# A change to a kernel

A Trainium2 kernel in raw Bass. Each change is traced through the code before it is run; then its result is given, and at the end why.

## The inputs

From the reference program:

~~~python
kernel_name = 'mk_adj_preln_d4_adj_r2_9d6167'
~~~

The reference program's inputs, by name, type and shape:

~~~text
x: float32 [4096, 128]
adj: float32 [4096, 4096]
L0_gnn_t: float32 [1]
L0_gnn_alpha: float32 [1]
L0_gnn_W: float32 [128, 128]
L0_gnn_b: float32 [128]
L1_gnn_ff0_w: float32 [2, 128, 128]
L1_gnn_ff1_w: float32 [2, 128, 128]
L1_gnn_attn_w: float32 [2, 256]
L1_gnn_g1: float32 [128]
L1_gnn_b1: float32 [128]
L1_gnn_g2: float32 [128]
L1_gnn_b2: float32 [128]
L2_gnn_cmt_weight: float32 [4096]
L2_gnn_W: float32 [128, 128]
L2_gnn_a: float32 [256]
~~~

## The kernel

This version passes the check below. Parts that the changes do not touch are left out, as marked.

~~~python
from contextlib import ExitStack
import concourse.bass as bass
from concourse import mybir
P = 128
ALU = mybir.AluOpType
ACT = mybir.ActivationFunctionType
F32 = mybir.dt.float32
U8 = mybir.dt.uint8
AX_X = mybir.AxisListType.X
EPS = 1e-5
class Steps:
    def __init__(self, eng, sem):
        self.eng, self.sem, self.done, self.extra = eng, sem, 0, None
    def mark(self, ins):
        ins.then_inc(self.sem, 1)
        self.done += 1
    def wait(self):
        self.eng.wait_ge(self.sem, self.done if self.extra is None else self.extra + self.done)
    def then(self, ins):
        self.mark(ins)
        self.wait()
    def enter(self, turn, per_turn):
        self.start, self.per_turn, self.extra = self.done, per_turn, turn * per_turn
    def leave(self, turns):
        assert self.done - self.start == self.per_turn, (self.done - self.start, self.per_turn)
        self.done, self.extra = self.start + self.per_turn * turns, None
def graph_layers(nc, x, adj, adj_t, diag, alpha, w0_t, bias0, ff0, ff0_t, ff1_t, attn, g1, b1, g2, b2,
                 w2, w2_t, a2, out, inputs1):
    N, D = x.shape
    T = N // P
    Q = 4
    S = T // Q
    QC = S * P
    DW = D + 1
    PW = D + 4
    HEADS = 2
# ... lines 37 to 43 stand in the diff
    with ExitStack() as ctx:
        def sb(name, shape, dt=F32):
            return ctx.enter_context(nc.sbuf_tensor(name, shape, dt))
        def sem(name):
            return ctx.enter_context(nc.semaphore(name))
        mask = sb("mask", [P, T * N], U8)
        X = sb("X", [P, T, D])
        G = sb("G", [P, 2, T, DW])
        ring = sb("ring", [P, 5, QC])
        U = sb("U", [P, S * DW])
        V = sb("V", [P, S, D])
        ident = sb("ident", [P, P])
        ff1T = sb("ff1T", [P, HEADS, D])
# ... lines 57 to 68 left out
        inv = sb("inv", [P, S])
        zero = sb("zero", [P, S])
        dsub = sb("dsub", [P, T])
        R = ring[:, 0, :]
        E = [ring[:, 1 + i, :] for i in range(EB)]
        spare = ring[:, 4, :]
        w0T = spare[:, 0:D]
        bias0_b = spare[:, D:2 * D]
        proj1 = spare[:, 2 * D:2 * D + PW]
        o = 2 * D + PW
        ff0T1 = spare[:, o:o + D]
        ff0raw = [spare[:, o + (1 + h) * D:o + (2 + h) * D] for h in range(HEADS)]
        w2raw = spare[:, o + 3 * D:o + 4 * D]
        proj2 = spare[:, o + D:o + 2 * D + 2]
# ... lines 83 to 88 stand in the diff
        twice, apart, squares = [parts[:, i, :] for i in range(3)]
        attnc = cols[:, 10:16]
        qv = cols[:, 16:22]
        hpart = [cols[:, 22 + c:23 + c] for c in range(2)]
        hmean = cols[:, 24:25]
# ... lines 94 to 96 left out
        acc = ctx.enter_context(nc.psum_tensor("acc", [P, NB, BANK], F32))
        turn = ctx.enter_context(nc.psum_tensor("turn", [P, 2 * BANK], F32))
        mix = ctx.enter_context(nc.psum_tensor("mix", [P, NB, BANK], F32))
# ... lines 100 to 103 left out
        rank = {1: score1[:, :, 0], 2: score1[:, :, 1], 3: score2[:, :, 0]}
        row = {1: score1[:, :, 2], 2: score1[:, :, 3], 3: score2[:, :, 1]}
        EARLY = T - S
        early_top = {1: 1, 3: 4}
        late_top = {1: 2, 2: 3, 3: 5}
        kept_rows = {1: 2, 2: 6, 3: 11}
        fixes = {1: 1, 3: 2}
        x_first, rest_normal = sem("x_first"), sem("rest_normal")
        x_loaded = [sem(f"x_loaded{q}") for q in range(Q)]
        w0_loaded, weights_loaded, w2_loaded = sem("w0_loaded"), sem("weights_loaded"), sem("w2_loaded")
        saved, back, stored = sem("saved"), sem("back"), sem("stored")
# ... lines 115 to 120 stand in the diff
        f2_var, f2_dev, f2_scale, f2_in = sem("f2_var"), sem("f2_dev"), sem("f2_scale"), sem("f2_in")
        f_turned, f_wide, f_projected, f_placed = sem("f_turned"), sem("f_wide"), sem("f_projected"), sem("f_placed")
        top_placed, top_spread, bias_made, row_shifted = sem("top_placed"), sem("top_spread"), sem("bias_made"), sem("row_shifted")
        rq_shifted, fix_made = sem("rq_shifted"), sem("fix_made")
        v_made, w_made, r_made = sem("v_made"), sem("w_made"), sem("r_made")
        g_scaled = [sem(f"g_scaled{part}") for part in range(Q)]
        half_summed, mean_ready, mean_spread, mean_kept = sem("half_summed"), sem("mean_ready"), sem("mean_spread"), sem("mean_kept")
        fall_made, fold_made, fixed_v, fixed_w = sem("fall_made"), sem("fold_made"), sem("fixed_v"), sem("fixed_w")
        acc_paused = [sem(f"acc_paused{b}") for b in range(NB - 1)]
        acc_scaled = sem("acc_scaled")
        rq_ready, rows_spread, rows_kept = sem("rq_ready"), sem("rows_spread"), sem("rows_kept")
        mask_made, slot_used, e_made, e_used, deep_used = sem("mask_made"), sem("slot_used"), sem("e_made"), sem("e_used"), sem("deep_used")
        acc_summed = [sem(f"acc_summed{b}") for b in range(NB)]
        acc_taken = sem("acc_taken")
        own_made = sem("own_made")
        inv_ready, divided = sem("inv_ready"), sem("divided")
        post_done = sem("post_done")
        n_var, n_dev, n_scale, n_norm = sem("n_var"), sem("n_dev"), sem("n_scale"), sem("n_norm")
        n_turned, n_wide, ff_done, exp_made, half_made = sem("n_turned"), sem("n_wide"), sem("ff_done"), sem("exp_made"), sem("half_made")
        elu_made, input_made = sem("elu_made"), sem("input_made")
        block = ctx.enter_context(nc.Block())
        def fixed(v):
            return isinstance(v, int)
        def span(t, start, n):
            return t[:, start:start + n] if fixed(start) else t[:, bass.ds(start, n)]
        def blocks(t, q, n=S, at=0):
# ... lines 147 to 152 stand in the diff
                    steps.enter(q - first if first else q, per_turn)
                body(q)
            if steps:
                steps.leave(last + 1 - first)
        def wait(eng, signal, count):
            if not fixed(count) or count > 0:
                eng.wait_ge(signal, count)
        @block.sync
# ... lines 161 to 181 stand in the diff
            layer0(0, range(2))
            load_x(S, S, x_loaded[1])
# ... lines 184 to 200 stand in the diff
            def bring_back(q):
                if fixed(q):
                    sp.wait_ge(post_done, 2 * Q)
                else:
                    sp.wait_ge(f_turned, q + 3 * Q)
                sp.dma_start(V[:, :, :].rearrange("p s d -> p (s d)"), span(inputs1, q * QC, QC)).then_inc(back, 16)
            bring_back(0)
            quarters(sp, 1, Q - 1, bring_back)
            sp.wait_ge(e_made, 3 * Q * T)
            layer3(0)
            quarters(sp, 1, Q - 1, layer3)
            for b in range(NB):
                sp.wait_ge(last_made, b + 1)
                some = slice(3 * b, 3 * b + width(b))
                sp.dma_start(out.rearrange("(t p) d -> p t d", p=P)[:, (Q - 1) * S:, :][:, some, :], V[:, some, :])\
                    .then_inc(stored, 16)
            sp.wait_ge(stored, 16 * (Q - 1 + NB))
        @block.gpsimd
        def _(pool):
            nc.gpsimd.memset(ident[:, :], 0.0).then_inc(ident_zero, 1)
# ... lines 221 to 230 stand in the diff
                    if k == 0 and s % 3 == 0:
                        wait(pe, acc_taken, n * NB - NB + b + 1 if not (fixed(n) and n == 0) else 0)
                    mm = pe.matmul(acc[:, b, (s % 3) * DW:(s % 3) * DW + DW], lhs[:, s * P:(s + 1) * P], g,
                                   start=(k == 0 and s % 3 == 0), stop=(k == T - 1), skip_group_check=True)
                    if k == T - 1 and (s % 3 == 2 or s == S - 1):
                        mm.then_inc(acc_summed[b], 1)
                    elif s == S - 1:
                        mm.then_inc(done, 1)
                    elif fix and k == EARLY - 1 and s % 3 == 2:
                        mm.then_inc(acc_paused[b], 1)
            def spread(col, dst):
                return pe.transpose(dst, col.broadcast_to([P, P]), ident[:, :])
# ... lines 243 to 246 left out
            def summed(q):
                def turned():
                    pe.wait_ge(own_made, q + 1)
                    for s in range(S):
                        mm = pe.transpose(turn[:, s * P:(s + 1) * P], U3[:, s, 0:D], ident[:, :])
                    mm.then_inc(f_turned, 1)
                def project():
# ... lines 254 to 260 left out
            def feed(p, at, weights, wide, spreads, posts):
                def turned():
# ... lines 263 to 265 left out
                def project():
                    pe.wait_ge(f_wide, at + 1)
                    if fixed(p) and p == 2 * Q:
                        pe.wait_ge(bias_made, late_top[2])
                    wait(pe, f_placed, at)
# ... lines 271 to 277 left out
            def post1(j, spreads, feeds):
                def turned():
# ... lines 280 to 282 left out
                def apply(h):
                    pe.wait_ge(n_wide, j + 1)
                    pe.wait_ge(f_placed, feeds)
                    for s in range(S):
                        mm = pe.matmul(mixed[:, s * P:(s + 1) * P], U[:, s * P:(s + 1) * P], ff1T[:, h, :],
                                       start=True, stop=True, skip_group_check=True)
                    mm.then_inc(ff_done, 1)
                return turned, apply
            def spread_top(i):
                pe.wait_ge(top_placed, i)
                spread(top, one).then_inc(top_spread, 1)
            def spread_rows(m, feeds=0):
                wait(pe, f_wide, feeds)
                pe.wait_ge(rq_ready, m + 1)
                wait(pe, rows_kept, m)
                for s in range(S):
                    mm = spread(rq[:, s:s + 1], turn[:, s * P:(s + 1) * P])
                mm.then_inc(rows_spread, 1)
            def run(h, q, hooks):
# ... lines 302 to 314 stand in the diff
                            pe.wait_ge(f_norm, 4 * Q + k // S + 1)
                        lhs, used = stream3[:, k % DEEP, :], deep_used
                    else:
                        pe.wait_ge(e_made, (n - Q) * T + k + 1)
                        if fixed(q) and q == 0 and k % S == 0:
                            if h == 2:
                                pe.wait_ge(f_placed, 2 * Q + k // S + 1)
                            else:
                                pe.wait_ge(g_scaled[k // S], fixes[h])
                        lhs, used = E[k % EB], e_used
                        if k == 0 and h != 2 and not (fixed(q) and q == 0):
                            pe.wait_ge(fixed_v, fixes[h])
                    products(n, k, lhs, G[:, h % 2, k, :], used, fixes[h] if h in fixes and fixed(q) and q == 0 else 0)
                    if k in hooks:
                        hooks[k]()
# ... lines 330 to 332 left out
            def scores_behind_projections():
                pe.wait_ge(weights_loaded, 16 * WEIGHTS)
                for h, raw in enumerate(ff0raw + [w2raw]):
                    mm = pe.matmul(one[:, 2 * h:2 * h + 2], raw, attnc[:, 2 * h:2 * h + 2], start=True, stop=True,
                                   skip_group_check=True)
                mm.then_inc(qv_summed, 1)
            run(0, 0, {28: scores_behind_projections})
# ... lines 340 to 350 stand in the diff
                turned, project = feed(q + 2 * Q, q + 2 * Q, ff0T1, D, m, q + Q)
                if first:
                    sum_turned, sum_project = summed(Q - 1)
                    own = feed(2 * Q - 1, 2 * Q - 1, proj1, PW, 1, Q)
                    hooks = {3: sum_turned, 5: sum_project,
                             18: own[0], 19: own[1], 20: lambda: spread_top(late_top[1]), 22: lambda: spread_rows(1),
                             25: lambda: spread_top(late_top[2]), 26: turned, 28: lambda: spread_rows(m, 2 * Q + 1), 29: project}
                else:
                    rows_turned, apply = post1(q - 1, m, q + 2 * Q)
                    hooks = {12: rows_turned, 14: lambda: apply(0), 23: turned, 26: project, 27: lambda: spread_rows(m, q + 2 * Q + 1)}
                run(1, q, hooks)
            stage1(0)
            quarters(pe, 1, Q - 1, stage1)
            def stage2(q):
                m = q + kept_rows[2]
                first = fixed(q) and q == 0
                rows_turned, apply = post1(q - 1 + Q, m, 3 * Q if first else q - 1 + 3 * Q)
                hooks = {11: rows_turned, 12: lambda: apply(0 if first else 1)} if not first else {11: rows_turned, 13: lambda: apply(0)}
                if not first:
                    turned, project = feed(q - 1 + 3 * Q, q - 1 + 3 * Q, proj2, D + 2, m, q + 2 * Q)
                    hooks.update({25: turned, 26 if fixed(q) else 29: project})
                if fixed(q) and q == Q - 1:
                    hooks[27] = lambda: spread_top(early_top[3])
                    hooks[29] = lambda: spread_rows(m)
                else:
                    hooks[27] = lambda: spread_rows(m, 0 if first else q + 3 * Q)
                run(2, q, hooks)
            stage2(0)
            pe.wait_ge(qv2_placed, 1)
            quarters(pe, 1, Q - 2, stage2)
# ... lines 381 to 387 left out
            turned, project = feed(4 * Q - 1, 4 * Q - 1, proj2, D + 2, kept_rows[3] - 1, 3 * Q)
            run(3, 0, {8: rows_turned, 9: lambda: apply(1), 18: turned, 19: project,
                       20: lambda: spread_top(late_top[3]), 21: lambda: spread_rows(kept_rows[3] - 1), 26: spread_mean,
                       28: lambda: spread_rows(kept_rows[3])})
            def stage3(q):
                run(3, q, {28: lambda: spread_rows(q + kept_rows[3])})
# ... lines 394 to 400 stand in the diff
                act.copy(seen, ident[:, 0:1])
            def ready(func):
                act.activation(warm[func], ident[:, 0:1], func)
            def normalise(dst, src, mul, add, func, done, n=S):
                for s in range(n):
                    ins = act.activation(dst(s), src(s), func, bias=add(s), scale=mul(s))
                if done is not None:
                    ins.then_inc(done, 1)
# ... lines 409 to 412 left out
            def deviation(got, n, done):
                act.wait_ge(got, n)
                act.activation(dev[:, :], var[:, :], ACT.Sqrt).then_inc(done, 1)
            def widen(got, n, done, scale_=None, bias_=None, halves=None):
                act.wait_ge(got, n)
                for c in range(2):
                    src, dst = turn[:, c * BANK:(c + 1) * BANK], U[:, c * BANK:(c + 1) * BANK]
                    if halves is not None:
                        ins = act.activation(dst, src, ACT.Identity, accum_out=hpart[c])
# ... lines 422 to 425 left out
                ins.then_inc(done, 1)
            def feed(h, p, q, between=(), ahead=None):
# ... lines 428 to 452 left out
                at = 2 * q + 1 if h == 1 else p
                if h in (1, 2):
                    widen(f_turned, at + 1, f_wide, g1c, b1c)
                else:
                    wait(act, half_summed, 0 if fixed(q) and q == 0 else q * 1)
# ... lines 458 to 460 left out
                act.wait_ge(f_projected, at + 1)
# ... lines 462 to 477 left out
            def early_exponentials(h):
                s_ = SLOPE[h]
                act.wait_ge(bias_made, early_top[h])
                act.activation(G[:, h % 2, 0:EARLY, D], rank[h][:, 0:EARLY], ACT.Exp, bias=vbias, scale=s_).then_inc(v_made, 1)
                act.activation(rank[h][:, 0:EARLY], rank[h][:, 0:EARLY], ACT.Exp, bias=wbias, scale=1.0 - s_).then_inc(w_made, 1)
                act.wait_ge(rq_shifted, fixes[h])
                act.activation(rq[:, :], rq[:, :], ACT.Exp, scale=-(1.0 - s_)).then_inc(rq_ready, 1)
            def exponentials(h):
# ... lines 486 to 488 left out
                act.activation(G[:, h % 2, lo:T, D], rank[h][:, lo:T], ACT.Exp, bias=vbias, scale=s_).then_inc(v_made, 1)
                act.activation(rank[h][:, lo:T], rank[h][:, lo:T], ACT.Exp, bias=wbias, scale=1.0 - s_).then_inc(w_made, 1)
# ... lines 491 to 503 left out
            def scale_g(h, part):
                act.wait_ge(v_made, early_top[h])
                for j in range(part * S, (part + 1) * S):
                    g = G[:, h % 2, j, :]
                    ins = act.activation(g[:, 0:D], g[:, 0:D], ACT.Copy, scale=g[:, D:D + 1])
                ins.then_inc(g_scaled[part], 1)
            def put_right(h):
                act.wait_ge(fix_made, fixes[h])
                act.activation(rank[h][:, 0:EARLY], rank[h][:, 0:EARLY], ACT.Copy, scale=wfix).then_inc(fixed_w, 1)
# ... lines 513 to 522 left out
            def rows_out():
                act.copy(R[:, 0:BANK], turn[:, 0:BANK])
                act.copy(R[:, BANK:2 * BANK], turn[:, BANK:2 * BANK]).then_inc(rows_kept, 1)
# ... lines 526 to 538 left out
            def layer_input(q):
# ... lines 540 to 544 left out
                act.dma_start(span(inputs1, q * QC, QC), V[:, :, :].rearrange("p s d -> p (s d)")).then_inc(saved, 16)
            def take(n, share=None):
                wait(act, post_done, n)
                for b in range(NB):
                    w = width(b) * DW
                    act.wait_ge(acc_summed[b], n + 1)
                    dst, src = U[:, b * 3 * DW:b * 3 * DW + w], acc[:, b, 0:w]
# ... lines 552 to 556 left out
            def post1(h, q, beside=()):
# ... lines 558 to 564 left out
                if h == 0:
                    act.wait_ge(saved, 16 * (q + 1) if fixed(q) else q * 16 + 16)
# ... lines 567 to 574 left out
                if h == 0:
                    act.wait_ge(elu_made, q + 1)
                    act.activation(V[:, :, :], V[:, :, :], ACT.Copy, bias=-1.0, scale=1.0 / HEADS).then_inc(half_made, 1)
# ... lines 578 to 586 left out
            def post0(q):
                take(q, alphac)
                ready(ACT.Sqrt)
                widen(f_turned, 2 * q + 1, f_wide)
            def stage0(q):
                post0(q - 1)
                act.wait_ge(post_done, q)
                feed(1, q - 1 + Q, q - 1)
            act.wait_ge(weights_loaded, 16 * WEIGHTS)
            act.wait_ge(qv_placed, 1)
            quarters(act, 1, Q - 1, stage0)
# ... lines 598 to 603 stand in the diff
            act.wait_ge(post_done, Q)
            feed(1, 2 * Q - 1, Q - 1, [lambda: ready(ACT.Exp)])
            late_rows(1)
            next_columns(1, 1)
            feed(2, 2 * Q, 0, [lambda: layer_input(0), lambda: rows_copy(1, 1)],
# ... lines 609 to 613 left out
            quarters(act, 1, Q - 2, lambda q: stage1(q, (1, q + 1)))
# ... lines 615 to 647 left out
            quarters(act, 1, Q - 2, stage3)
            stage3(Q - 1, rows=False)
            stage3(Q, rows=False)
            def store(q):
                take(q + 4 * Q)
                act.wait_ge(post_done, q + 4 * Q + 1)
                act.dma_start(span(out.rearrange("(t p) d -> p t d", p=P), q * S, S), V[:, :, :]).then_inc(stored, 16)
            quarters(act, 0, Q - 2, store)
            take(5 * Q - 1)
# ... lines 657 to 663 stand in the diff
            def wide(t):
                return t[:, :].unsqueeze(2).broadcast_to([P, S, D])
            def statistics(src, made):
                def half():
                    for s in range(S // 2):
                        dve.bn_stats(stats[:, s, :], src(s))
                def rest():
                    for s in range(S // 2, S):
                        ins = dve.bn_stats(stats[:, s, :], src(s))
                    st.then(ins)
                    dve.tensor_tensor(twice, stats[:, :, 1], stats[:, :, 4], ALU.add)
                    dve.tensor_tensor(apart, stats[:, :, 1], stats[:, :, 4], ALU.subtract)
                    st.then(dve.tensor_tensor(squares, stats[:, :, 2], stats[:, :, 5], ALU.add))
                    dve.tensor_scalar(mean[:, :], twice, 0.5, None, ALU.mult)
                    dve.tensor_tensor(apart, apart, apart, ALU.mult)
                    st.then(dve.tensor_scalar(squares, squares, 1.0 / D, EPS, ALU.mult, ALU.add))
                    dve.scalar_tensor_tensor(var[:, :], apart, 0.25, squares, ALU.mult, ALU.add).then_inc(made, 1)
                return [half, rest]
            def scales(got, n, done, keep=None):
                dve.wait_ge(got, n)
                st.then(dve.reciprocal(scale[:, :], dev[:, :]))
# ... lines 685 to 687 left out
                ins = dve.scalar_tensor_tensor(shift[:, :], mean[:, :], -1.0, scale[:, :], ALU.mult, ALU.mult)
# ... lines 689 to 691 left out
                ins.then_inc(done, 1)
            def feed(h, p, q):
# ... lines 694 to 701 left out
                def halves():
                    dve.wait_ge(f_wide, p + 1)
                    wait(dve, half_summed, 0 if fixed(q) and q == 0 else q * 1)
                    dve.scalar_tensor_tensor(hmean, hpart[0], hpart[1], hmean, ALU.add, ALU.add).then_inc(half_summed, 1)
# ... lines 706 to 714 left out
            def early_of(h):
                def first():
                    dve.wait_ge(f_placed, 2 * Q - 2 if h == 1 else 4 * Q - 1)
                    dve.reduce_max(top, rank[h][:, 0:EARLY], AX_X).then_inc(top_placed, 1)
                def second():
# ... lines 720 to 725 left out
                    dve.tensor_scalar(rq[:, :], row[h][:, 0:S], first_top, 0.0, ALU.add, ALU.max).then_inc(rq_shifted, 1)
                return [first, second]
            def biases(h, largest):
                dve.tensor_scalar(vbias, largest, -SLOPE[h], None, ALU.mult)
                dve.tensor_scalar(wbias, largest, -(1.0 - SLOPE[h]), None, ALU.mult).then_inc(bias_made, 1)
            def top_of(h):
                late = h in fixes
                def first():
                    dve.wait_ge(f_placed, 2 * Q if h < 3 else 4 * Q)
                    dve.reduce_max(top, rank[h][:, EARLY if late else 0:T], AX_X).then_inc(top_placed, 1)
                def second():
# ... lines 737 to 753 left out
                    dve.tensor_scalar(row[h], row[h], bigc, 0.0, ALU.add, ALU.max).then_inc(row_shifted, 1)
                return [first, second]
            def scale_sums(h):
                dve.wait_ge(fold_made, fixes[h])
                for b in range(NB):
# ... lines 759 to 765 left out
                    dve.tensor_tensor(sums, sums, f, ALU.mult).then_inc(acc_scaled, 1)
            def scale_g(h, part):
                if part == 0:
                    dve.wait_ge(v_made, early_top[h])
                elif part == Q - 1:
                    dve.wait_ge(v_made, late_top[h])
                gp = G[:, h % 2, part * S:(part + 1) * S, :]
                v = gp[:, :, D:D + 1].broadcast_to([P, S, D])
                dve.tensor_tensor(gp[:, :, 0:D], gp[:, :, 0:D], v, ALU.mult).then_inc(g_scaled[part], 1)
            def run(h, q, hooks):
                m = q + (h - 1) * Q
                early = fixed(q) and q == 0 and h in fixes
                dve.wait_ge(rows_kept, q + kept_rows[h] - (1 if early else 0))
                if early:
                    dve.wait_ge(w_made, early_top[h])
                elif fixed(q) and q == 0:
                    dve.wait_ge(w_made, late_top[h])
                elif h in fixes:
                    dve.wait_ge(fixed_w, fixes[h])
                for k in range(T):
                    if early and k == EARLY:
                        dve.wait_ge(rows_kept, kept_rows[h])
                        dve.wait_ge(w_made, late_top[h])
# ... lines 789 to 794 stand in the diff
                            dve.wait_ge(acc_summed[NB - 1], Q)
                    elif k == 0:
# ... lines 797 to 808 stand in the diff
            for i in range(2):
                dve.memset(G[:, i, :, D], 1.0)
            st.mark(dve.memset(hmean, 0.0))
            own = [feed(0, p, p) for p in range(Q)]
# ... lines 813 to 818 left out
            for s in range(S // 2, S):
                ins = dve.tensor_scalar(G[:, 0, s, 0:D], X[:, s, :], scale[:, s:s + 1], shift[:, s:s + 1], ALU.mult, ALU.add)
            st.then(ins)
            dve.tensor_scalar(G[:, 0, S // 2:S, 0:D], G[:, 0, S // 2:S, 0:D], 0.0, None, ALU.max).then_inc(rest_normal, 1)
# ... lines 823 to 831 stand in the diff
            def prepare():
                dve.wait_ge(weights_loaded, 16 * WEIGHTS)
                dve.tensor_scalar(restc, alphac, -1.0, 1.0, ALU.mult, ALU.add)
                st.mark(dve.tensor_scalar(dsub[:, :], dsub[:, :], 0.0, -1.0, ALU.is_gt, ALU.add))
                dve.wait_ge(qv_summed, 1)
                st.then(dve.tensor_copy(qv, one[:, 0:6]))
                for c, i in enumerate((1, 3, 0, 2)):
                    ins = dve.tensor_copy(proj1[:, D + c:D + c + 1], qv[:, i:i + 1])
                ins.then_inc(qv_placed, 1)
            masks(0, at([0, 1, 2, 6, 7, 9, 14, 15, 17], own_feed(1) + own_feed(2) + own_feed(3)))
            prepare()
            dve.wait_ge(consts_made, 1)
# ... lines 844 to 858 stand in the diff
                    for s in range(S):
                        ins = dve.scalar_tensor_tensor(V[:, s, :], mixed3[:, s, :], inv[:, s:s + 1], bias0_b,
                                                       ALU.mult, ALU.add)
                    ins.then_inc(f_placed, 1)
                def add():
                    dve.wait_ge(f_placed, 2 * q + 1)
                    dve.scalar_tensor_tensor(blocks(X, q), V3, 0.0, blocks(X, q), ALU.max, ALU.add)\
                        .then_inc(post_done, 1)
                    dve.wait_ge(post_done, q + 1)
                def self_loops():
                    dve.wait_ge(mask_made, (q + 1) * T)
                    for s in range(S):
                        ins = dve.tensor_tensor(diagonal(q, s), diagonal(q, s), ident[:, :], ALU.max)
                    st.mark(ins)
# ... lines 873 to 882 stand in the diff
                def divisors():
                    dve.wait_ge(acc_taken, (n + 1) * NB)
                    st.mark(dve.reciprocal(inv[:, :], Ud))
                def residual():
# ... lines 887 to 891 left out
                    for s in range(S):
                        ins = dve.scalar_tensor_tensor(U3[:, s, 0:D], U3[:, s, 0:D], inv[:, s:s + 1], V[:, s, :], ALU.mult, ALU.add)
                    st.then(ins)
# ... lines 895 to 900 left out
                def elu():
                    dve.wait_ge(exp_made, j + 1)
                    ins = dve.scalar_tensor_tensor(V3, V3, 1.0, mixed3, ALU.min, ALU.add)
                    if h == 0:
                        ins.then_inc(elu_made, 1)
                    else:
                        st.mark(ins)
                def add():
                    if h == 0:
                        dve.wait_ge(half_made, q + 1)
                        ins = dve.tensor_tensor(blocks(X, q), blocks(X, q), V3, ALU.add)
                    else:
                        st.wait()
                        ins = dve.scalar_tensor_tensor(blocks(X, q), V3, 1.0 / HEADS, blocks(X, q), ALU.mult, ALU.add)
                    ins.then_inc(post_done, 1)
                    dve.wait_ge(post_done, n + 1)
                def own_pattern():
                    dve.wait_ge(e_made, (n - Q + 1) * T)
                    for s in range(S):
                        ins = dve.scalar_tensor_tensor(diagonal(q, s), ident[:, :], blocks(dsub, q, 1, s),
                                                       diagonal(q, s), ALU.mult, ALU.add)
                    st.mark(ins)
                steps = [divisors, residual] + statistics(lambda s: U3[:, s, 0:D], n_var) + [scal, elu, add]
                return steps if h == 0 else steps + [own_pattern]
            def late_steps(h):
# ... lines 926 to 932 stand in the diff
            dve.wait_ge(w2_loaded, 16)
            dve.tensor_copy(proj2[:, D:D + 1], qv[:, 5:6])
            dve.tensor_copy(proj2[:, D + 1:D + 2], qv[:, 4:5]).then_inc(qv2_placed, 1)
            def stage2(q, more={}):
                run(2, q, at([1, 4, 6, 8, 10, 16, 18, 13, 19, 21, 23, 28],
                             post1(1, q - 1) + feed(3, q - 1 + 3 * Q, q - 1)) | more)
            quarters(dve, 1, Q - 2, stage2, st, STAGE2)
            stage2(Q - 1, dict(zip((29, 30), early_of(3))))
            scale_g(3, 0)
            def mean_of_all():
                dve.wait_ge(half_summed, Q)
                dve.tensor_scalar(hmean, hmean, 1.0 / N, None, ALU.mult).then_inc(mean_ready, 1)
# ... lines 945 to 948 left out
            run(3, 0, at([1, 2, 3, 5, 7, 12, 13, 14, 16, 18, 21, 22, 23, 24, 25, 27, 29],
                         last[:-1] + feed(3, 4 * Q - 1, Q - 1) + late_steps(3) + [mean_of_all, keep_mean]
                         + [lambda: st.mark(dve.memset(G[:, 0, :, D], 1.0)) or last[-1]()]))
            def post2(q):
                def divisors():
                    dve.wait_ge(acc_taken, (q + 3 * Q + 1) * NB)
                    st.then(dve.tensor_scalar(zero[:, :], Ud, 0.0, None, ALU.is_equal))
                    st.then(dve.tensor_tensor(inv[:, :], Ud, zero[:, :], ALU.add))
                    dve.reciprocal(inv[:, :], inv[:, :]).then_inc(inv_ready, 1)
# ... lines 958 to 960 left out
                def add():
# ... lines 962 to 967 left out
            quarters(dve, 1, Q - 2, stage3, st, STAGE3)
# ... lines 969 to 971 left out
            def post3(q):
                dve.wait_ge(acc_taken, (q + 4 * Q + 1) * NB)
                st.then(dve.tensor_scalar(zero[:, :], Ud, 0.0, None, ALU.is_equal))
                st.then(dve.tensor_tensor(inv[:, :], Ud, zero[:, :], ALU.add))
                st.then(dve.reciprocal(inv[:, :], inv[:, :]))
                st.then(dve.tensor_scalar(zero[:, :], zero[:, :], -1.0, 1.0, ALU.mult, ALU.add))
                st.then(dve.tensor_tensor(inv[:, :], inv[:, :], zero[:, :], ALU.mult))
                if not fixed(q):
                    dve.wait_ge(stored, q * 16)
                for s in range(S):
                    ins = dve.scalar_tensor_tensor(V[:, s, :], U3[:, s, 0:D], inv[:, s:s + 1], blocks(X, q, 1, s)[:, 0, :],
                                                   ALU.mult, ALU.add)
                ins.then_inc(post_done, 1)
            post3(0)
            quarters(dve, 1, Q - 2, post3, st, 5)
            dve.wait_ge(stored, (Q - 1) * 16)
            for b in range(NB):
# ... lines 989 to 999 stand in the diff
                ins.then_inc(last_made, 1)
def kernel(**inputs):
    import numpy as np
    import concourse.bacc as bacc
# ... lines 1004 to 1006 left out
    given = {
        "x": g["x"], "adj": g["adj"], "adj_t": g["adj"].T, "diag": g["adj"].diagonal().reshape(-1, P).T,
        "alpha": g["L0_gnn_alpha"],
        "w0_t": g["L0_gnn_W"].T, "bias0": g["L0_gnn_b"],
        "ff0": g["L1_gnn_ff0_w"], "ff0_t": g["L1_gnn_ff0_w"].transpose(0, 2, 1),
        "ff1_t": g["L1_gnn_ff1_w"].transpose(0, 2, 1), "attn": g["L1_gnn_attn_w"].reshape(4, P).T,
        "g1": g["L1_gnn_g1"], "b1": g["L1_gnn_b1"], "g2": g["L1_gnn_g2"], "b2": g["L1_gnn_b2"],
        "w2": g["L2_gnn_W"], "w2_t": g["L2_gnn_W"].T, "a2": g["L2_gnn_a"].reshape(2, P).T,
# ... lines 1015 to 1025 left out
~~~

## The check

Each version is built for the chip and then run in the instruction-level simulator with its race detector on. The run must end, and the outputs must be finite and agree with the reference within bounds. A version can fail by a data race, a semaphore race, a deadlock, NaN or inf, wrong values, a read of memory that it has not written, or a refusal by the build. The simulator fills memory that was never written with NaN and refuses most reads of bytes that still belong to an earlier tile.

## Change 1, to the kernel above

~~~diff
--- before.py
+++ after.py
@@ -37,7 +37,9 @@
     BANK = 512
     NB = (S + 2) // 3
     STREAM = 4
-    DEEP = 8
+    FIRST = 8
+    DEEP = 32
+    LATE = 2
     EB = 3
     WEIGHTS = 15
     WARM = 38
@@ -83,6 +85,7 @@
         mean2 = spare[:, o + 2 * D + 2:o + 3 * D + 2]
         fold, later = [spare[:, o + 4 * D + i * S:o + 4 * D + (i + 1) * S] for i in range(2)]
         stream3 = mask[:, 0:DEEP * QC * 4].bitcast(F32).rearrange("p (s c) -> p s c", c=QC)
+        stream0 = mask[:, (Q - 1) * T * QC:].bitcast(F32).rearrange("p (s c) -> p s c", c=QC)
         U3 = U[:, :].rearrange("p (s d) -> p s d", d=DW)
         flat = U[:, 0:S * D]
         g1c, b1c, g2c, b2c, alphac, restc, top, bigc, wbias, vbias = [cols[:, i:i + 1] for i in range(10)]
@@ -115,6 +118,7 @@
         last_made = sem("last_made")
         slot_loaded = [sem(f"slot_loaded{i}") for i in range(STREAM)]
         deep_loaded = [sem(f"deep_loaded{i}") for i in range(DEEP)]
+        first_loaded = [sem(f"first_loaded{i}") for i in range(FIRST)]
         consts_made, ident_zero, dve_step = sem("consts_made"), sem("ident_zero"), sem("dve_step")
         qv_summed, qv_placed, qv2_placed = sem("qv_summed"), sem("qv_placed"), sem("qv2_placed")
         f_var, f_dev, f_scale, f_norm = sem("f_var"), sem("f_dev"), sem("f_scale"), sem("f_norm")
@@ -147,6 +151,14 @@
             return span(t, q * S + at, n)
         def width(b):
             return min(3, S - 3 * b)
+        def last_of(q):
+            return fixed(q) and q == Q - 1
+        def tile0(q, k):
+            return ring[:, k % STREAM, :] if last_of(q) else stream0[:, k % FIRST, :]
+        def loaded0(q, k):
+            if last_of(q):
+                return slot_loaded[k % STREAM], (k // STREAM + 1) * 16
+            return first_loaded[k % FIRST], (q * (T // FIRST) + k // FIRST + 1) * 16
         def quarters(eng, first, last, body, steps=None, per_turn=0):
             with eng.Fori(first, last + 1) as q:
                 if steps:
@@ -161,21 +173,27 @@
         def _(sp):
             def load_x(t, n, loaded):
                 sp.dma_start(X[:, t:t + n, :], x[t * P:(t + n) * P, :].rearrange("(s p) d -> p s d", p=P)).then_inc(loaded, 16)
-            def stream(src, slots, loaded, used, h, q, some=range(T)):
-                L = len(loaded)
+            def layer0(q, some=range(T)):
+                L = STREAM if last_of(q) else FIRST
                 for k in some:
                     if k >= L:
-                        sp.wait_ge(used, q * (T - 1) + k - L + 1)
-                    elif not fixed(q) and k == L - 1:
-                        sp.wait_ge(acc_summed[NB - 1], q + h * Q)
-                    elif not fixed(q):
-                        sp.wait_ge(used, q * (T - 1) + k - L + 2)
-                    sp.dma_start(slots(k % L), span(src[k * P:(k + 1) * P, :], q * QC, QC))\
-                        .then_inc(loaded[k % L], 16)
-            def layer0(q, some=range(T)):
-                stream(adj_t, lambda s: ring[:, s, :], slot_loaded, slot_used, 0, q, some)
+                        sp.wait_ge(slot_used, q * (T - 1) + k - L + 1)
+                        sp.wait_ge(mask_made, q * T + k - L + 1)
+                    elif 0 < q < Q - 1:
+                        if k == L - 1:
+                            sp.wait_ge(acc_summed[NB - 1], q)
+                        else:
+                            sp.wait_ge(slot_used, q * (T - 1) + k - L + 2)
+                        sp.wait_ge(mask_made, q * T + k - L + 1)
+                    sp.dma_start(tile0(q, k), span(adj_t[k * P:(k + 1) * P, :], q * QC, QC)).then_inc(loaded0(q, k)[0], 16)
             def layer3(q):
-                stream(adj, lambda s: stream3[:, s, :], deep_loaded, deep_used, 4, q)
+                for k in range(T):
+                    if not fixed(q):
+                        if k == T - 1:
+                            sp.wait_ge(acc_summed[NB - 1], q + 4 * Q)
+                        else:
+                            sp.wait_ge(deep_used, (q - 1) * (T - 1) + k + 1)
+                    sp.dma_start(stream3[:, k, :], span(adj[k * P:(k + 1) * P, :], q * QC, QC)).then_inc(deep_loaded[k], 16)
             load_x(0, S // 2, x_first)
             load_x(S // 2, S // 2, x_loaded[0])
             sp.dma_start(w0T, w0_t).then_inc(w0_loaded, 16)
@@ -184,17 +202,9 @@
             layer0(0, range(2, STREAM))
             load_x(2 * S, S, x_loaded[2])
             load_x(3 * S, S, x_loaded[3])
-            loads = [(bias0_b, bias0.partition_broadcast(P)), (alphac, alpha.partition_broadcast(P)),
-                     (w2raw, w2_t), (attnc[:, 0:4], attn), (attnc[:, 4:6], a2), (dsub[:, :], diag),
-                     (proj1[:, 0:D], ff0_t[0]), (ff0T1, ff0_t[1])]
-            loads += [(ff0raw[h], ff0[h]) for h in range(HEADS)]
-            loads += [(c, v.rearrange("(c o) -> c o", o=1)) for c, v in ((g1c, g1), (b1c, b1), (g2c, g2), (b2c, b2))]
-            loads += [(ff1T[:, :, :], ff1_t.rearrange("h c o -> c h o"))]
-            assert len(loads) == WEIGHTS
-            for dst, src in loads:
-                sp.dma_start(dst, src).then_inc(weights_loaded, 16)
             layer0(0, range(STREAM, T))
-            quarters(sp, 1, Q - 1, layer0)
+            for q in range(1, Q):
+                layer0(q)
             sp.wait_ge(qv_summed, 1)
             sp.dma_start(proj2[:, 0:D], w2).then_inc(w2_loaded, 16)
             sp.wait_ge(saved, 16 * Q)
@@ -221,10 +231,19 @@
             pool.wait_ge(ident_zero, 1)
             nc.gpsimd.affine_select(out=ident[:, :], in_=ident[:, :], compare_op=ALU.not_equal, fill=1.0,
                                     base=0, pattern=[[-1, P]], channel_multiplier=1).then_inc(consts_made, 1)
+            loads = [(bias0_b, bias0.partition_broadcast(P)), (alphac, alpha.partition_broadcast(P)),
+                     (w2raw, w2_t), (attnc[:, 0:4], attn), (attnc[:, 4:6], a2), (dsub[:, :], diag),
+                     (proj1[:, 0:D], ff0_t[0]), (ff0T1, ff0_t[1])]
+            loads += [(ff0raw[h], ff0[h]) for h in range(HEADS)]
+            loads += [(c, v.rearrange("(c o) -> c o", o=1)) for c, v in ((g1c, g1), (b1c, b1), (g2c, g2), (b2c, b2))]
+            loads += [(ff1T[:, :, :], ff1_t.rearrange("h c o -> c h o"))]
+            assert len(loads) == WEIGHTS
+            for dst, src in loads:
+                pool.dma_start(dst, src).then_inc(weights_loaded, 16)
         @block.tensor
         def _(pe):
-            def products(n, k, lhs, g, done, fix):
-                for s in range(S):
+            def products(n, k, lhs, g, done, fix, some=range(S)):
+                for s in some:
                     b = s // 3
                     if fix and k == EARLY and s % 3 == 0:
                         pe.wait_ge(acc_scaled, fix * NB - NB + b + 1)
@@ -302,13 +321,12 @@
                 n = q + h * Q
                 for k in range(T):
                     if h == 0:
-                        pe.wait_ge(slot_loaded[k % STREAM], (q * (T // STREAM) + k // STREAM + 1) * 16)
-                        pe.wait_ge(mask_made, q * T + k + 1)
+                        pe.wait_ge(*loaded0(q, k))
                         if fixed(q) and q == 0 and k % S == 0:
                             pe.wait_ge(f_norm, k // S + 1)
                         if fixed(q) and q == 0 and k == S // 2:
                             pe.wait_ge(rest_normal, 1)
-                        lhs, used = ring[:, k % STREAM, :], slot_used
+                        lhs, used = tile0(q, k), slot_used
                     elif h == 4:
                         pe.wait_ge(deep_loaded[k % DEEP], (q * (T // DEEP) + k // DEEP + 1) * 16)
                         if fixed(q) and q == 0 and k % S == 0:
@@ -340,11 +358,11 @@
             def stage0(q, more={}):
                 sum_turned, sum_project = summed(q - 1)
                 turned, project = feed(Q + q - 1, 2 * q - 1, proj1, PW, 0, q)
-                run(0, q, {3: sum_turned, 5: sum_project, 21: turned, 24: project} | more)
+                run(0, q, {3: sum_turned, 5: sum_project, 19: turned, 22: project} | more)
             pe.wait_ge(w0_loaded, 16)
             pe.wait_ge(qv_placed, 1)
             quarters(pe, 1, Q - 2, stage0)
-            stage0(Q - 1, {27: lambda: spread_top(early_top[1]), 30: lambda: spread_rows(0)})
+            stage0(Q - 1, {25: lambda: spread_top(early_top[1]), 28: lambda: spread_rows(0)})
             def stage1(q):
                 m = q + kept_rows[1]
                 first = fixed(q) and q == 0
@@ -394,7 +412,11 @@
             quarters(pe, 1, Q - 2, stage3)
             run(3, Q - 1, {})
             run(4, 0, {})
-            quarters(pe, 1, Q - 1, lambda q: run(4, q, {}))
+            quarters(pe, 1, Q - 2, lambda q: run(4, q, {}))
+            for some in (range(3 * LATE), range(3 * LATE, S)):
+                for k in range(T):
+                    pe.wait_ge(deep_loaded[k], Q * 16)
+                    products(5 * Q - 1, k, stream3[:, k, :], G[:, 0, k, :], deep_used, 0, some)
         @block.scalar
         def _(act):
             def settle():
@@ -598,6 +620,7 @@
             early_exponentials(1)
             act.wait_ge(rows_spread, 1)
             act.wait_ge(slot_used, (Q - 1) * (T - 1) + T - STREAM + 1)
+            act.wait_ge(mask_made, (Q - 1) * T + T - STREAM + 1)
             rows_out()
             post0(Q - 1)
             scale_g(1, 2)
@@ -657,7 +680,7 @@
         @block.vector
         def _(dve):
             st = Steps(dve, dve_step)
-            STAGE0, STAGE1, STAGE2, STAGE3 = 19, 6, 12, 7
+            STAGE0, STAGE1, STAGE2, STAGE3 = 17, 6, 12, 7
             V3 = V[:, :, :]
             Uf = U3[:, :, 0:D]
             Ud = U3[:, :, D]
@@ -789,6 +812,8 @@
                     if k >= EB:
                         dve.wait_ge(e_used, m * (T - 1) + k - EB + 1)
                     elif fixed(q) and m == 0:
+                        if k == 0:
+                            dve.wait_ge(mask_made, Q * T)
                         if k < EB - 1:
                             dve.wait_ge(slot_used, Q * (T - 1) - 1 + k)
                         else:
@@ -797,12 +822,12 @@
                         wait(dve, e_used, m * (T - 1))
                     elif k == 1:
                         dve.wait_ge(acc_summed[NB - 1], m + Q)
-                    dve.scalar_tensor_tensor(E[k % EB], R, rank[h][:, k:k + 1], span(mask, q * QC + k * N, QC),
+                    dve.scalar_tensor_tensor(E[k % EB], R, rank[h][:, k:k + 1], span(mask, (q * T + k) * QC, QC),
                                              ALU.max, ALU.mult).then_inc(e_made, 1)
                     if k in hooks:
                         hooks[k]()
             def diagonal(q, s):
-                return span(mask, q * (S * (N + P)) + s * (N + P), P)
+                return span(mask, q * ((T + S) * QC) + s * (QC + P), P)
             def at(ks, steps):
                 assert len(ks) == len(steps)
                 return dict(zip(ks, steps))
@@ -823,9 +848,12 @@
             def own_feed(q):
                 return [lambda: (dve.wait_ge(x_loaded[q], 16), own[q][0]())] + own[q][1:]
             def masks(q, hooks):
+                if fixed(q) and q == Q - 1:
+                    dve.wait_ge(acc_summed[NB - 1], Q - 1)
+                    dve.wait_ge(mask_made, (Q - 1) * T)
                 for k in range(T):
-                    dve.wait_ge(slot_loaded[k % STREAM], (q * (T // STREAM) + k // STREAM + 1) * 16)
-                    dve.tensor_scalar(span(mask, q * QC + k * N, QC), ring[:, k % STREAM, :], 0.0, None,
+                    dve.wait_ge(*loaded0(q, k))
+                    dve.tensor_scalar(span(mask, (q * T + k) * QC, QC), tile0(q, k), 0.0, None,
                                       ALU.is_gt).then_inc(mask_made, 1)
                     if k in hooks:
                         hooks[k]()
@@ -844,15 +872,13 @@
             def post0(q):
                 def own_part():
                     dve.wait_ge(acc_taken, (q + 1) * NB)
+                    st.then(dve.tensor_scalar(inv[:, :], Ud, restc, None, ALU.add))
                     dve.scalar_tensor_tensor(Uf, blocks(G[:, 0, :, :], q)[:, :, 0:D], restc, Uf, ALU.mult, ALU.add)\
                         .then_inc(own_made, 1)
                 def divisors():
-                    st.then(dve.tensor_scalar(inv[:, :], Ud, restc, None, ALU.add))
-                    st.then(dve.tensor_scalar(zero[:, :], inv[:, :], 0.0, None, ALU.is_equal))
-                    st.then(dve.tensor_tensor(inv[:, :], inv[:, :], zero[:, :], ALU.add))
-                    st.mark(dve.reciprocal(inv[:, :], inv[:, :]))
-                    st.then(dve.tensor_scalar(zero[:, :], zero[:, :], -1.0, 1.0, ALU.mult, ALU.add))
-                    st.mark(dve.tensor_tensor(inv[:, :], inv[:, :], zero[:, :], ALU.mult))
+                    st.then(dve.scalar_tensor_tensor(zero[:, :], inv[:, :], 0.0, inv[:, :], ALU.is_equal, ALU.add))
+                    st.then(dve.reciprocal(zero[:, :], zero[:, :]))
+                    st.mark(dve.scalar_tensor_tensor(inv[:, :], inv[:, :], 0.0, zero[:, :], ALU.not_equal, ALU.mult))
                 def bias():
                     dve.wait_ge(f_projected, 2 * q + 1)
                     st.wait()
@@ -873,10 +899,10 @@
                 return [own_part, divisors, bias, add, self_loops]
             def stage0(q, more={}):
                 post, fed = post0(q - 1), feed(1, q - 1 + Q, q - 1)
-                masks(q, at([1, 2, 7, 8, 20, 9, 10, 12, 14, 15, 17], post + fed) | more)
+                masks(q, at([1, 2, 6, 7, 18, 8, 9, 10, 12, 13, 15], post + fed) | more)
             quarters(dve, 1, Q - 2, stage0, st, STAGE0)
             early = early_of(1)
-            stage0(Q - 1, {28: early[0], 30: early[1], 31: lambda: (scale_g(1, 0), scale_g(1, 1))})
+            stage0(Q - 1, {26: early[0], 28: early[1], 30: lambda: scale_g(1, 0), 31: lambda: scale_g(1, 1)})
             def post1(h, q):
                 j = q + h * Q
                 n = j + Q
@@ -926,7 +952,7 @@
                 first, second = top_of(h)
                 return [lambda: (first(), second()), lambda: scale_g(h, Q - 1), lambda: scale_sums(h)]
             other, last = top_of(2), post0(Q - 1)
-            run(1, 0, at([1, 2, 6, 7, 8, 9, 11, 14, 15, 17, 21, 23, 24, 25, 28, 31],
+            run(1, 0, at([1, 2, 9, 10, 11, 12, 13, 15, 16, 18, 23, 25, 26, 27, 28, 31],
                          last[:-1] + feed(1, 2 * Q - 1, Q - 1) + late_steps(1) + other + last[-1:]))
             quarters(dve, 1, Q - 1, lambda q: run(1, q, at([1, 5, 7, 9, 11, 18, 20], post1(0, q - 1))), st, STAGE1)
             run(2, 0, at([1, 3, 5, 8, 10, 17, 20], post1(0, Q - 1)))
@@ -989,11 +1015,9 @@
                 dve.wait_ge(acc_taken, (5 * Q - 1) * NB + b + 1)
                 some = slice(3 * b, 3 * b + width(b))
                 z, i = zero[:, some], inv[:, some]
-                st.then(dve.tensor_scalar(z, U3[:, some, D], 0.0, None, ALU.is_equal))
-                st.then(dve.tensor_tensor(i, U3[:, some, D], z, ALU.add))
-                st.then(dve.reciprocal(i, i))
-                st.then(dve.tensor_scalar(z, z, -1.0, 1.0, ALU.mult, ALU.add))
-                st.then(dve.tensor_tensor(i, i, z, ALU.mult))
+                st.then(dve.scalar_tensor_tensor(z, U3[:, some, D], 0.0, U3[:, some, D], ALU.is_equal, ALU.add))
+                st.then(dve.reciprocal(z, z))
+                st.then(dve.scalar_tensor_tensor(i, U3[:, some, D], 0.0, z, ALU.not_equal, ALU.mult))
                 for s in range(3 * b, 3 * b + width(b)):
                     ins = dve.scalar_tensor_tensor(V[:, s, :], U3[:, s, 0:D], inv[:, s:s + 1], X[:, (Q - 1) * S + s, :],
                                                    ALU.mult, ALU.add)
~~~

### Trace

1. Hunks in order.
 - Constants: FIRST=8, DEEP 8→32, LATE=2.
 - `stream0`, an F32 view on the last quarter of `mask`.
 - Eight `first_loaded` semaphores, and helpers `last_of`, `tile0`, `loaded0`.
 - Sync: `layer0` and `layer3` rewritten; 15 weight loads moved to gpsimd.
 - PE: `products(some=)`, no `mask_made` wait in layer 0, hooks moved, last run split.
 - ACT: one added `mask_made` wait.
 - DVE: STAGE0 19→17, mask layout `(q*T+k)*QC`, `diagonal`, waits in `masks`, hook positions, shorter divisor chains.

2. Sizes. Hooks reach k=31 and T=32 fits them: N=4096, S=8, QC=1024, NB=3, EARLY=24. `mask` has 131072 bytes per partition. `stream0` starts at 3*32*1024=98304 and holds 32768 bytes, eight 4096-byte tiles. `stream3` is 32*4096=131072 bytes, all of `mask`. No allocation grows. The visible semaphore names sum to about 126, below the 256 on the core, of which some are reserved.

3. Layer 0 loads, q=0: k<8 needs nothing. k=8 waits `slot_used`≥1 and `mask_made`≥1, both readers of tile 0. q=1, k=0: `slot_used`≥31-6=25, tile 24 of q=0, the same slot; `mask_made`≥25. k=7: `acc_summed[2]`≥1 and `mask_made`≥32. q=2, k=20: `slot_used`≥75, `mask_made`≥77, tile 12 on both. q=3 uses ring slots 0..3, unused before; k=4 waits 94 and 97, tile 0. Counts: `first_loaded[0]` at q=2,k=24 is (8+3+1)*16=192, the twelfth load. `slot_loaded[3]` at k=31 is 128, the eighth. Loads on a slot never overlap, since PE waited on the former one.

4. Are masks written over live raw tiles? For q=0..2 they go below 98304. For q=3, `masks` waits `acc_summed[NB-1]`≥3 (PE finished three runs, and matmuls complete in order by the Trainium skill's TensorE page) and `mask_made`≥96. Every load into `stream0` was awaited by those readers. The region is free.

5. PE no longer waits for masks, so who protects ring reuse? ACT writes R, slot 0, after `slot_used`≥122 (tile 28) and the added `mask_made`≥125 (also tile 28). DVE writes E in slots 1..3 after `mask_made`≥128, then `slot_used`≥123, 124 and `acc_summed[2]`≥4: tiles 29, 30, 31. Each match is exact. The lost PE wait also ordered the memset of G's column D. DVE's `st.mark(memset(hmean))` follows that memset, and `st.then` in the first statistics waits a count including it before `f_var`; the chain to `f_norm` through the omitted lines 813-818 cannot be read in full, but `f_norm` stands on the statistics.

6. Layout. `diagonal(q,s)`: row tile qS+s, column sP gives (qT+qS+s)*1024+s*128, equal to `q*((T+S)*QC)+s*(QC+P)`. `run` reads `(q*T+k)*QC`, as written.

7. Deadlock in stage0(3), with four slots. PE stops after tile 5 for the projection; DVE blocks in `bias` after mask 6, which needs only tile 2 used. PE stops after 19 for `turned`; DVE's feed ends at 15. PE stops after 22; DVE's `early[0]` at 26 needs tile 26, loaded once tile 22 is used. PE stops after 25 for `top_placed`, DVE acts at 26. PE stops after 28 for `rq_ready`; DVE's `second` at 28 needs PE tile 24. DVE 30 needs tile 26. All can be reached.

8. Run(1,0), EB=3: E(k) needs PE tile k-3. The 16 positions match 4+6+3+2+1 steps. PE stops after 18 for the feed; DVE's last feed step is after E(18). PE stops after 20 for `top_placed` 2; DVE's step at 23 needs `e_used`≥21, tile 20, just met. PE's rows at 22 supply `rows_kept` 2 for DVE k=24. PE tile 24 waits `g_scaled[3]` and `acc_scaled`; DVE at 25 needs tile 22, at 26 needs `e_used`≥24, tile 23. That is met, with no tile to spare. PE stops after 25 for top 3; DVE 27 needs tile 24, DVE 28 needs tile 25. Bias at 9 needs tile 6, past PE's projection at 5. No cycle.

9. Step counts. `divisors` had 6 marks and now has 3; `own_part` gains 1; the total falls by 2, so 17 satisfies `leave`. Stage hooks: 11 positions, 5+6 steps.

10. Arithmetic. z=(i==0)+i, reciprocal, then (i!=0)*z: same value as before, zero for zero. Each dependent op follows `st.then`; `bias` starts with `st.wait`. Early writing of `inv` in `own_part`: the previous reader was `bias`, and `add` waited for its `f_placed`. `Ud` is column D and is not overwritten by `Uf`. The final loop works on slices b with its own U columns after `acc_taken`.

11. Weights on gpsimd: destinations are SBUF, no cast or transpose, which the Trainium skill's DMA page allows on that queue. Readers still wait for the full 16*15=240. `proj2`, over `ff0raw`, is written after `qv_summed`, which follows that wait. `w0T` is a separate range with its own semaphore.

12. `layer3`: q=0 begins after `e_made`≥384, the last of all mask reads, which now must cover the whole mask and does. q=1: `deep_used`≥k+1, tile k of q=0; k=31 waits `acc_summed[2]`≥17. q=3, k=0: 63, and 62 incs end q=1, so tile 0 of q=2 is done; k=31 waits 19. Each deep semaphore rises once per quarter; the last pass waits 64.

13. Split last run: columns 0..5 start banks 0 and 1 at s=0,3; columns 6,7 start bank 2 at s=6. Waits on `acc_taken` are 55, 56, 57. `acc_summed` rises at s=2, 5, 7, once per bank. ACT takes banks 0 and 1 while PE writes bank 2, so the PSUM page's collision rule is respected. `deep_used` rises only in the second pass, and no printed wait needs it sooner.

14. Weighing: the riskiest new access is the raw tile living inside the final mask quarter; the two waits at the head of `masks(3)` close it. Among the tightest schedule points is `scale_sums` at 26, which is still reachable. Residual doubt lies in omitted hook bodies. The forecast is a pass.

Verdict before the run: it passes the check (chance of passing: 86 in 100).

### Result

The version passed the check. It also gave the right result on a Trainium2 chip.

## Why change 1 passed

A near version failed with a data race:

~~~text
RaceCondition: Single-core race (core 0)
WRITE(U) without proper synchronization with prior op READ(U) which is DVE instruction #120, but this WRITE is only synchronized with DVE instructions through #118.
Prior Instruction I-7549 : DVE TensorScalarPtr out=[dt.float32@inv_set:[[8, 128], [1, 8]]] in=[dt.float32@U_set+128:[[1032, 128], [129, 8]], dt.float32@cols_set+5:[[32, 128], [1, 1]]] op0=AluOpType.add reverse0=False op1=AluOpType.bypass reverse1=False apply_transpose=False is_tensor_scalar_addr=False is_scalar_tensor_tensor=False is_tensor_tensor_scan=False negate_second_output=False  update:S[dve_step]++1
[cut]
~~~

From that version to this one:

~~~diff
--- before.py
+++ after.py
@@ -873,8 +873,8 @@
                 def own_part():
                     dve.wait_ge(acc_taken, (q + 1) * NB)
+                    st.then(dve.tensor_scalar(inv[:, :], Ud, restc, None, ALU.add))
                     dve.scalar_tensor_tensor(Uf, blocks(G[:, 0, :, :], q)[:, :, 0:D], restc, Uf, ALU.mult, ALU.add)\
                         .then_inc(own_made, 1)
                 def divisors():
-                    st.then(dve.tensor_scalar(inv[:, :], Ud, restc, None, ALU.add))
                     st.then(dve.scalar_tensor_tensor(zero[:, :], inv[:, :], 0.0, inv[:, :], ALU.is_equal, ALU.add))
                     st.then(dve.reciprocal(zero[:, :], zero[:, :]))
~~~

The weakest place is the column `Ud` of `U`. `own_made` frees PE to transpose `U3`; PE then raises `f_turned`, and ACT's `widen(f_turned, 2 * q + 1, f_wide)` writes the first 1024 elements of `U` per partition, which include column D of seven of the eight blocks.

In the earlier passing kernel `divisors` read `Ud` after `own_made`. PE's tile 3 there waited `mask_made` ≥ q*T + 4, and DVE issued that mask only after the hook at 2, whose `st.then` had waited for the read. The change removes this PE wait, so `own_made` alone must cover the read.

The new `st.then(dve.tensor_scalar(inv[:, :], Ud, restc, None, ALU.add))` stands before the instruction that raises `own_made`. The read has completed before PE, and through it ACT, may proceed.

The near version read `Ud` afterwards. Its message names that read: output `inv_set`, input `U_set+128` with step 129 and count 8, and `cols_set+5`, which is `restc`. The writer is not named; it is likely ACT's `widen`.

The rule comes from the code and the message: a signal covers only reads completed before it is raised. The near version was not run on the chip as far as shown. The last quarter, inside `run(1, 0, ...)`, still has PE's `e_made` wait.

The trace in hindsight. The forecast was right, but no step closes the deciding risk. Step 5 asks what the lost PE wait ordered and names only ring reuse and the memset of G's column D; it misses the read of `Ud`. Step 10 checks the early write of `inv` and says `Ud` "is not overwritten by Uf", which is true, but it leaves out ACT's `widen`, which does overwrite seven of its eight elements. Step 14 ranks the raw tiles in `mask` as riskiest instead.

The recount gives 126 semaphores, step total 17, and waits 94, 97, 122, 125, 63 and 55 to 57, as the trace has them. Steps 5 and 14 lean on left-out lines; the simulator pass settles those doubts for the simulator, and the chip run gave the right result.

To carry over. When a change removes a cross-engine wait, list every buffer access that the awaited engine completed before that signal, including small reads inside hooks, and check that each completes before some remaining signal on the path to the next writer and, for a write, to the next reader too.
